# Graph layer: edge MLP, sum by destination, node MLP, layer norm

A Trainium2 kernel in Tile, and a series of changes to it. Each change is traced through the code, then its result is given.

The kernel computes node tables `A` and `B` in DRAM, the later part of `B` during the early steps, and walks 261 steps of up to six 128-edge tiles. In each step `edge_part` multiplies selection and edge rows into a PSUM tile `pc`, `node_part` adds the gathered source rows and applies Relu into `h`, and one step later `collect` sums `h` by destination into a 480-column window `ps`, with edge counts in `pn`. The list `UPD` splits the steps into K periods; at the end of each, `close` copies the window to SBUF, `carry` passes its overlap on, and `update` to `store` run the node MLP, residual, normalisation and output rows over the following steps. PSUM tags `pc` and `sums` have two slots each and `cnt` one; waits between engines are generated from the tracked reads and writes. `checks` sets `flag_i` when the input does not fit the windows, and then a slower general path recomputes everything.

## The inputs

The reference program's inputs, by name, type and shape:

~~~text
x: float32 [12500, 64]
src: int32 [200000]
dst: int32 [200000]
edge_attr_32: float32 [200000, 32]
L0_gnn_mW1: float32 [160, 128]
L0_gnn_mb1: float32 [128]
L0_gnn_mW2: float32 [128, 64]
L0_gnn_mb2: float32 [64]
L0_gnn_uW1: float32 [128, 128]
L0_gnn_ub1: float32 [128]
L0_gnn_uW2: float32 [128, 64]
L0_gnn_ub2: float32 [64]
~~~

## The kernel

This version passes the check below.

~~~python
from contextlib import ExitStack
import numpy as np
import concourse.bass as bass
import concourse.tile as tile
from concourse import mybir
from concourse.masks import make_identity
from concourse._compat import with_exitstack
F32 = mybir.dt.float32
I32 = mybir.dt.int32
AF = mybir.ActivationFunctionType
ALU = mybir.AluOpType
AX = mybir.AxisListType
ET = mybir.EngineType
P = 128
N, D, DE, DH = 12500, 64, 32, 128
E = 200000
EPS = 1e-5
NB = -(-N // P)
NPAD = NB * P
NT = -(-E // P)
SUB = 6
SUP = 12
NSUP = -(-NT // SUP)
NTP = NSUP * SUP
EPAD = NTP * P
NSUB = -(-NT // SUB)
WIN = 32
TPP = -(-NTP // P)
EBULK = TPP * P * P
PADDST = -100000
PADWIN = 1000000
EK, SK = (0, P - DE), (DE, DE + WIN)
ROWB = 9
XG = 10
NCH = 8
HB = NCH // 2
EARLY = NCH * P
GE = 26
BS = 11
UB = 4
NCOL = (-(-N // P) + UB) * P
UN = 448
UW = UN + WIN
ONE = D - 1
LS = 8
def shared(g):
    return next((n for n in (12, 6, 4, 3, 2) if n * 2 * N * P * (g + 1) <= (WIN - 8) * E * NSUP), 1)
def opener(t):
    return t - t % SUP % shared(t // SUP)
def listed(s):
    return sorted({opener(t) for t in range(s * SUB, (s + 1) * SUB)})
LISTS = [t for s in range(NSUP * SUP // SUB) for t in (listed(s) + [listed(s)[-1]] * LS)[:LS]]
XCOLS = NB * P
XBASE = 8320
U8 = mybir.dt.uint8
YBASE = XBASE + 4 * XCOLS
BEGIN, FINAL = 11, 255
RATES = 0.47, 0.42
SWING = 0.04
def progress(s, early=0.0):
    s = max(s + 1 - BEGIN, 0)
    return s * (RATES[0] + (RATES[1] - RATES[0]) * s / (2 * NSUB)) + (early if s else 0.0)
COPIED = []
for s in range(NSUB):
    while min(progress(s), progress(s, -SWING if s % 2 else SWING)) >= len(COPIED) + 1 and s + 3 < FINAL:
        COPIED.append(s + 3)
LAST = 4 * (N - 1)
ACTS, CHUNK = 68, 8
def updates():
    def node(s):
        return N * min(1.0, s * SUB * P / E) ** 2
    at = [0]
    for s in range(1, NSUB):
        if s > at[-1] and node(s + 1) - node(at[-1]) > UN - WIN:
            at.append(s)
    at = [a for a in at if a < NSUB - 32]
    steps = -(-(NSUB - 2 - at[-1]) // 4)
    return at + [at[-1] + -(-(NSUB - 2 - at[-1]) * (i + 1) // steps) for i in range(steps)]
UPD = updates()
UL = min(UB * P, -(-int(N * (1 - (UPD[-1] * SUB * P / E) ** 2) + WIN) // 64) * 64)
@with_exitstack
def gnn_kernel(ctx: ExitStack, tc: tile.TileContext, x1T, x, eT, e_rows, src, src_row, dst, dst_row, wlist, wrow, wnext, whalf,
               mW1, mb1, mW2, mb2, uW1, ub1, uW2, ub2, out):
    nc = tc.nc
    const = ctx.enter_context(tc.tile_pool(name="const", bufs=1))
    dram = ctx.enter_context(tc.tile_pool(name="dram", bufs=1, space=bass.MemoryType.DRAM))
    psum = ctx.enter_context(tc.tile_pool(name="psum", bufs=2, space=bass.MemoryType.PSUM))
    A = dram.tile([NPAD, DH], F32, name="tab_a")
    B = dram.tile([NPAD, DH], F32, name="tab_b")
    B0 = dram.tile([EARLY, DH], F32, name="tab_b0")
    BF = mybir.dt.bfloat16
    K = len(UPD)
    xtop = const.tile([P, XCOLS], F32, name="xtop")
    xbot = const.tile([P, XCOLS], F32, name="xbot")
    src_s = const.tile([P, NT], I32, name="src_s")
    wint = const.tile([1, len(LISTS)], I32, name="wint")
    past = const.tile([1, 1], F32, name="past")
    col_a = const.tile([P, 2, P, 2], I32, name="col_a")
    w1b = const.tile([P, DH], F32, name="w1b")
    b1 = const.tile([P, DH], F32, name="b1")
    sums_s = [const.tile([P, UW], F32, name=f"sums_s{k}") for k in range(2)]
    xw = [const.tile([P, UB * P], F32, name=f"xw{k}") for k in range(2)]
    hT = const.tile([DH, UB * P], F32, name="hTu")
    rhs = [const.tile([P, SUP // 2, DH], F32, name=f"rhs{k}") for k in range(2)]
    operand = [const.tile([P, SUP // 2, P], F32, name=f"l{k}") for k in range(3)]
    w1a = const.tile([P, DH], F32, name="w1a")
    w2 = const.tile([DH, D], F32, name="w2")
    b2c = const.tile([D, 1], F32, name="b2c")
    u1a = const.tile([D, DH], F32, name="u1a")
    uz = const.tile([P, DH], F32, name="uz")
    ub1_s = const.tile([DH, 1], F32, name="ub1_s")
    u2 = const.tile([DH, D], F32, name="u2")
    ux = const.tile([P, D], F32, name="ux")
    w2u = const.tile([DH, DH], F32, name="w2u")
    ident = const.tile([P, P], F32, name="ident")
    eps = const.tile([P, 1], F32, name="eps")
    ones = const.tile([P, 1], F32, name="ones")
    slot_i = const.tile([P, WIN], I32, name="slot_i")
    pidx_i = const.tile([P, 1], I32, name="pidx_i")
    pidx = const.tile([P, 1], F32, name="pidx")
    one = const.tile([P, 1], BF, name="one")
    zero_b = const.tile([P, UW], BF, name="zero_b")
    cpool = ctx.enter_context(tc.tile_pool(name="cpsum", bufs=1, space=bass.MemoryType.PSUM))
    cps = cpool.tile([P, WIN + SUP], F32, name="cps")
    slot = cps[:, :WIN]
    drc = const.tile([P, NT], F32, name="drc")
    flag_i = const.tile([1, 1], I32, name="flag_i")
    usup = const.tile([1, K], I32, name="usup")
    ustep = const.tile([1, K], I32, name="ustep")
    woff = const.tile([1, len(LISTS)], I32, name="woff")
    wh = const.tile([P, NTP // 2], I32, name="wh")
    wa = const.tile([SUP, NSUP], I32, name="wa")
    wb = const.tile([SUP, NSUP], I32, name="wb")
    rows = ctx.enter_context(tc.tile_pool(name="rows", bufs=ROWB))
    xg = {}
    def frees(s):
        a = (XG + 1) // 2 + s - XG - ROWB
        return min(2 * a + 1, XG - 1) if a < (XG + 1) // 2 else XG + a - (XG + 1) // 2
    def tiles(s):
        return range(s * SUB, min((s + 1) * SUB, NT))
    def gathered_tiles(s):
        return tiles(s)[:SUB - 2 * (s in COPIED)]
    def gather(s):
        if s >= XG or s % 2 == 0:
            buf = rows.tile([P, SUB, DH], F32, name="xg")
        else:
            buf = xg[s - 1][0]
        if s < XG:
            a = buf.rearrange("p k (b d) -> p (k b) d", d=D)[:, s % 2 * SUB:(s % 2 + 1) * SUB, :]
        else:
            a = buf.rearrange("p (b k) d -> p k b d", b=2)
        for i, t in enumerate(gathered_tiles(s)):
            nc.gpsimd.indirect_dma_start(
                out=a[:, i, :] if s < XG else a[:, i // 2, i % 2, :], out_offset=None, in_=A[:, :] if s >= XG else x[:, :],
                in_offset=bass.IndirectOffsetOnAxis(ap=src_s[:, t:t + 1], axis=0))
        xg[s] = buf, a
    with tc.tile_pool(name="sup", bufs=2) as sup, tc.tile_pool(name="work", bufs=2) as work, tc.manual_schedule():
        L, S, SB, xs, hs, pcs, sums = {}, {}, {}, {}, {}, {}, {}
        pt = psum.tile([P, SUB // 2, P], F32, name="pt", tag="sums")
        def loadd(g):
            l = operand[g % 3]
            o = g * SUP * P
            dv = dst_row[:, o:o + SUP * P].rearrange("o (k b e) -> o b k e", b=2, e=P)
            for b in range(2):
                q = SK[b]
                nc.sync.dma_start(l[q:q + WIN].bitcast(I32), dv[:, b].broadcast_to([WIN, SUP // 2, P]))
            L[g] = l
        def select(g, at=None):
            nt = min(SUP, NT - g * SUP)
            l = L[g]
            c = WIN + SUP // 2 * (g % 2)
            node = cps[:, c:c + SUP // 2]
            nc.vector.tensor_scalar(node, wh[:, g * SUP // 2:(g + 1) * SUP // 2], pidx, None, op0=ALU.add)
            for r in ([slice(0, P)] if g > 2 else [slice(q, q + WIN) for q in SK]):
                nc.vector.tensor_tensor(l[r], l[r].bitcast(I32),
                                        node[r].unsqueeze(2).broadcast_to([r.stop - r.start, SUP // 2, P]),
                                        op=ALU.is_equal)
            if at is not None:
                join(fetch(quota(at), CHUNK))
            s = sup.tile([P, SUP, WIN], F32, name="sel")
            nc.vector.tensor_tensor(s[:, :nt], slot.unsqueeze(1).broadcast_to([P, nt, WIN]),
                                    drc[:, g * SUP:g * SUP + nt].unsqueeze(2).broadcast_to([P, nt, WIN]),
                                    op=ALU.is_equal)
            S[g] = s
        def counts(g):
            SB[g] = S[g].bitcast(BF).rearrange("p k (w h) -> p k w h", h=2)
        def load(g):
            for b in range(2):
                q = EK[b]
                nc.sync.dma_start(L[g][q:q + DE], eT[g, b])
        def windows(s):
            g = s // (SUP // SUB)
            n = shared(g)
            r = rhs[g % 2]
            tab, last = (B0, EARLY - WIN) if g < GE else (B, N - 1)
            at = [t for t in listed(s) if t < NT]
            skip = sum(t < s * SUB for t in at)
            if skip == len(at):
                return
            _, ws = nc.values_load_multi_w_load_instructions(
                wint[0:1, s * LS:s * LS + len(at)], engines=[ET.SP], min_val=0, max_val=last,
                skip_runtime_bounds_check_because="destinations are node numbers")
            for t, w in list(zip(at, ws))[skip:]:
                k, b = divmod(t % SUP, 2) if n == 1 else (t % SUP // n, 0)
                if n == 1:
                    nc.sync.dma_start(r[SK[b]:SK[b] + WIN, k, :], tab[bass.ds(w, WIN), :])
                else:
                    nc.sync.dma_start(r[SK[0]:SK[1] + WIN, k, :],
                                      tab[bass.ds(w, WIN), :].unsqueeze(0).broadcast_to([2, WIN, DH]))
        def transpose(s):
            a = xg.pop(s)[1]
            xt = work.tile([P, SUB // 2, P], F32, name="xt", bufs=1)
            for k in range(SUB // 2):
                nc.tensor.transpose(pt[:, k, :], a[:, 2 * k:2 * k + 2].rearrange("p k d -> p (k d)"), ident)
            nc.scalar.copy(xt, pt)
            xs[s] = xt
        def columns_list():
            cols = work.tile([P, 2, 2, P], I32, name="cols", tag="tb")
            for r in range(2):
                n = min(P, NSUB - 1 - r * P)
                v = src_row[:, (r * P * SUB + SUB - 2) * P:]
                nc.sync.dma_start(cols[:n, r].rearrange("k b e -> k (b e)"),
                                  bass.AP(v.tensor, v.offset, [[SUB * P, n], [1, 2 * P]]))
                for b, base in enumerate((XBASE, YBASE)):
                    nc.vector.tensor_scalar(col_a[:n, r, :, b], cols[:n, r, b], 4.0, float(base), op0=ALU.mult, op1=ALU.add)
        x8, y8 = xtop.bitcast(U8), xbot.bitcast(U8)
        def portion(s, total, early=(0.0, 0.0)):
            found = []
            for j, c in enumerate(COPIED):
                lo, hi = (min(max(int((progress(s + d, early[d + 1]) - j) * total / 2 + 1e-6) * 2, 0), total) for d in (-1, 0))
                if lo < hi:
                    if c not in xc:
                        xc[c] = work.tile([P, P], F32, name="xc")
                    found.append((xc[c], c, lo, hi))
            return found
        def addresses(k, a, m, engine):
            _, v = nc.values_load_multi_w_load_instructions(
                col_a[k % P:k % P + 1, k // P].rearrange("k e b -> k (e b)")[:, 2 * a:2 * m], engines=[engine], min_val=XBASE,
                max_val=YBASE + LAST, skip_runtime_bounds_check_because="sources are node numbers")
            v = [w.with_bounds(min_val=base, max_val=base + LAST, guaranteed_mod_val=0, out_of_modulus=4)
                 for w, base in zip(v, (XBASE, YBASE) * (m - a))]
            return [(e, x8[:, bass.ds(v[2 * (e - a)] - XBASE, 4)], y8[:, bass.ds(v[2 * (e - a) + 1] - YBASE, 4)])
                    for e in range(a, m)]
        def share(todo, part, of):
            n = -(-len(todo) // of)
            todo = todo[part * n:part * n + n]
            while todo:
                o, k, a = todo[0]
                m = min(len([t for t in todo if t[1] == k]), CHUNK // 2)
                todo = todo[m:]
                yield o, k, a, a + 2 * m
        def singly(s, part, of):
            todo = [(o, k, e) for o, k, lo, hi in portion(s, ACTS) for e in range(lo, hi, 2)]
            for o, k, a, m in share(todo, part, of):
                for e, top, bot in addresses(k, a, m, ET.Activation):
                    nc.scalar.activation(o[:, e:e + 1], top.bitcast(F32), AF.Identity, bias=bot.bitcast(F32))
        def quota(s):
            if s not in quotas:
                early = [-SWING if (s + d) % 2 else SWING for d in (-1, 0)]
                quotas[s] = [(o, c, ACTS + e) for o, c, lo, hi in portion(s, P - ACTS, early) for e in range(lo, hi, 2)]
            return quotas[s]
        def fetch(todo, n):
            ready = []
            while todo and n:
                o, c, a = todo[0]
                m = min(len([t for t in todo if t[1] == c]), n // 2)
                del todo[:m]
                n -= 2 * m
                ready += [(o, *x) for x in addresses(c, a, a + 2 * m, ET.DVE)]
            return ready
        def join(ready):
            for o, e, top, bot in ready:
                nc.vector.tensor_tensor(o[:, e:e + 1].bitcast(I32), top.bitcast(I32), bot.bitcast(I32),
                                        op=ALU.bitwise_or)
        quotas = {}
        xc = {}
        def parts(n):
            if n == SUB:
                return [(slice(0, 2), SUB // 2)]
            return [(slice(b, b + 1), (n - b + 1) // 2) for b in range(2) if n > b]
        def edge_part(s):
            n = len(tiles(s))
            g, j = divmod(s, SUP // SUB)
            pc = psum.tile([P, 2, 4, DH], F32, name="pc")[:, :, :SUB // 2]
            for i in range(n):
                k, b = divmod(i, 2)
                q, m = 64 * b, j * SUB // 2 + k
                w = m if shared(g) == 1 else (j * SUB + i) // shared(g)
                copied = s in COPIED and i >= SUB - 2
                nc.tensor.matmul(pc[:, b, k, :], L[g][q:q + 64, m, :], rhs[g % 2][q:q + 64, w, :],
                                 start=s >= XG or k == 0, stop=s >= XG and not copied)
                if copied:
                    nc.tensor.matmul(pc[:, b, k, :], xc[s][q:q + 64], w1a[q:q + 64], start=False, stop=True)
            pcs[s] = pc
        def node_part(s):
            n = len(tiles(s))
            pc = pcs.pop(s)
            h = work.tile([P, 2, SUB // 2, DH], F32, name="h")
            if s < XG:
                xt = xs.pop(s)
                for i in range(n):
                    k, b = divmod(i, 2)
                    q = 64 * b
                    nc.tensor.matmul(pc[:, b, k, :], xt[q:q + 64, k, :], w1a[q:q + 64], start=False,
                                     stop=i + 2 >= n)
                nc.scalar.activation(h, pc, AF.Relu)
            else:
                a = xg.pop(s)[0].rearrange("p (b k) f -> p b k f", b=2)
                m = SUB // 2 - (s in COPIED)
                todo = quota(s)
                if n == SUB:
                    nc.vector.tensor_tensor(pc[:, :, :m], pc[:, :, :m], a[:, :, :m], op=ALU.add)
                    ready = fetch(todo, CHUNK - 2 * (s in COPIED))
                    nc.vector.tensor_scalar(h, pc, 0.0, None, op0=ALU.max)
                else:
                    for b, m in parts(n):
                        nc.vector.tensor_tensor(pc[:, b, :m], pc[:, b, :m], a[:, b, :m], op=ALU.add)
                        nc.vector.tensor_scalar(h[:, b, :m], pc[:, b, :m], 0.0, None, op0=ALU.max)
                    ready = []
                join(ready + fetch(todo, CHUNK))
            hs[s] = h
        def opened(u):
            ps = psum.tile([DH, UW], F32, name="sums")
            pn = psum.tile([1, UW], F32, name="cnt", bufs=1)
            nc.tensor.matmul(ps, zero_b[:, :P], zero_b, start=True, stop=False)
            sums[u] = ps, pn
        def collect(s):
            n = len(tiles(s))
            g, j = divmod(s, SUP // SUB)
            k0 = j * SUB
            u = period[s]
            ends = s == NSUB - 1 or period[s + 1] != u
            if s == 0 or period[s - 1] != u:
                opened(u)
            ps, pn = sums[u]
            h = hs.pop(s)
            at = [t for t in listed(s) if t < NT]
            _, ws = nc.values_load_multi_w_load_instructions(
                woff[0:1, s * LS:s * LS + len(at)], engines=[ET.PE], min_val=0, max_val=UW - WIN,
                skip_runtime_bounds_check_because="they are limited to this")
            ws = [ws[at.index(opener(t))] for t in tiles(s)]
            if s == 0 or period[s - 1] != u:
                nc.tensor.matmul(pn, zero_b[:, 0:1], zero_b, start=True, stop=False)
            for i in range(n):
                nc.tensor.matmul(pn[:, bass.ds(ws[i], WIN)], one, SB[g][:, k0 + i, :, 1], start=False,
                                 stop=ends and i == n - 1)
            for i in range(n):
                nc.tensor.matmul(ps[:, bass.ds(ws[i], WIN)], h[:, i % 2, i // 2, :], S[g][:, k0 + i, :],
                                 start=False, stop=ends and i == n - 1)
        def carry(u):
            d = nc.values_load(ustep[0:1, u:u + 1], engines=[ET.PE], min_val=0, max_val=UW - WIN,
                               skip_runtime_bounds_check_because="they are limited to this")
            ps, pn = sums[u]
            nc.tensor.matmul(ps[:, :WIN], ident, sums_s[(u - 1) % 2][:, bass.ds(d, WIN)], start=False, stop=False)
            nc.tensor.matmul(pn[:, :WIN], ident[:, 0:1], xw[(u - 1) % 2][:, bass.ds(d, WIN)], start=False, stop=False)
        def close(u):
            ps, pn = sums.pop(u)
            nc.scalar.copy(xw[u % 2][0:1, :UW], pn)
            nc.scalar.copy(sums_s[u % 2], ps)
        us = {}
        def width(u):
            return UN if u + 1 < K else UL
        def blocks(u):
            return UB if u + 1 < K else -(-UL // P)
        def columns(u):
            n0 = nc.values_load(usup[0:1, u:u + 1], engines=[ET.SP], min_val=0, max_val=N - 1,
                                skip_runtime_bounds_check_because="destinations are node numbers")
            nc.sync.dma_start(xw[u % 2][ONE:, :width(u)], x1T[:, bass.ds(n0, width(u))])
            us[u] = n0
        def update(u):
            n = width(u)
            pu = psum.tile([DH, UN], F32, name="pu", tag="pc")[:, :n]
            nc.tensor.matmul(pu, uz, xw[u % 2][:, :n], start=True, stop=False)
            nc.tensor.matmul(pu, w2u, sums_s[u % 2][:, :n], start=False, stop=True)
            pus[u] = pu
        def activated(u):
            nc.scalar.activation(hT[:, :width(u)], pus.pop(u), AF.Relu, bias=ub1_s)
        pus = {}
        def residual(u):
            py = psum.tile([P, UB, D], F32, name="py", tag="sums" if u + 2 == K else "pc")
            for i in range(blocks(u)):
                nc.tensor.matmul(py[:, i], xw[u % 2][:, i * P:(i + 1) * P], ux, start=i == 0, stop=False)
            for i in range(blocks(u)):
                nc.tensor.matmul(py[:, i], hT[:, i * P:(i + 1) * P], u2, start=False, stop=i + 1 == blocks(u))
            ys[u] = py
        def evacuate(u):
            y = work.tile([P, UB, D], F32, name="y")
            nc.scalar.copy(y, ys[u])
            ys[u] = y
        def statistics(u):
            st = work.tile([P, UB, nc.vector.BN_STATS_DIM], F32, name="st")
            mv = work.tile([P, UB, nc.vector.BN_AGGR_DIM], F32, name="mv")
            for i in range(blocks(u)):
                nc.vector.bn_stats(out=st[:, i], in_=ys[u][:, i])
            for i in range(blocks(u)):
                nc.vector.bn_aggr(out=mv[:, i], in_=st[:, i])
            mvs[u] = mv
        def deviation(u):
            sd = work.tile([P, UB], F32, name="sd")
            nc.scalar.activation(sd[:, :blocks(u)], mvs[u][:, :blocks(u), 1], AF.Sqrt, bias=eps)
            sds[u] = sd
        def norm(u):
            y, mv, sd = ys.pop(u), mvs.pop(u), sds.pop(u)
            rs = work.tile([P, UB], F32, name="rs")
            nc.vector.reciprocal(rs[:, :blocks(u)], sd[:, :blocks(u)])
            o = work.tile([P, UB, D], F32, name="y") if u + 1 == K else y
            for i in range(blocks(u)):
                nc.vector.tensor_scalar(o[:, i], y[:, i], mv[:, i, 0:1], rs[:, i:i + 1],
                                        op0=ALU.subtract, op1=ALU.mult)
            us[u] = (us[u], o)
        ys, mvs, sds = {}, {}, {}
        def store(u):
            n0, o = us.pop(u)
            nc.sync.dma_start(out[bass.ds(n0, blocks(u) * P), :].rearrange("(c p) d -> p c d", p=P), o[:, :blocks(u)])
        WCH = 1024
        def relative(a, b):
            wbc = work.tile([P, WCH], I32, name="wbc", tag="tb")
            nc.sync.dma_start(dst_s[:, a:b], dst[:, a:b])
            nc.sync.dma_start(wbc[:, :b - a], wrow[:, a:b].broadcast_to([P, b - a]))
            nc.vector.tensor_tensor(drc[:, a:b], dst_s[:, a:b], wbc[:, :b - a], op=ALU.subtract)
        def halves(a, b):
            for h in range(2):
                nc.sync.dma_start(wh[64 * h:64 * h + 64, a:b], whalf[h:h + 1, a:b].broadcast_to([64, b - a]))
        Av, Bv, B0v = (t.rearrange("(c p) f -> p c f", p=P) for t in (A, B, B0))
        full = NB // NCH * NCH * P
        xfull, yfull = (v[:, :full].rearrange("d (c i n) -> d c i n", i=NCH, n=P) for v in (xtop, xbot))
        xchunks = x1T[1:, :full].rearrange("d (c i n) -> d c i n", i=NCH, n=P)
        def spread(c):
            n = min(NCH, NB - c)
            return [(h, min(HB, n - HB * h)) for h in range(2) if n > HB * h]
        def columns_of(h, a, b, queue):
            m = min(b, NB // NCH)
            if m > a:
                queue.dma_start((yfull if h else xfull)[64 * h:64 * h + 64, a:m, HB * h:HB * h + HB],
                                xchunks[:, a:m, HB * h:HB * h + HB])
            if b > m and not h:
                queue.dma_start(xtop[:D, m * NCH * P:], x1T[1:, m * NCH * P:XCOLS])
        def others(a, b):
            nc.sync.dma_start(xfull[:D, a:b, HB:], xchunks[:, a:b, HB:])
            nc.sync.dma_start(yfull[D:, a:b, :HB], xchunks[:, a:b, :HB])
            if b == NB // NCH:
                nc.sync.dma_start(xbot[D:, full:], x1T[1:, full:XCOLS])
        def zeros(i, n):
            w = XCOLS // n
            for t in (xtop[D:], xbot[:D]):
                nc.scalar.activation(t[:, i * w:(i + 1) * w], ident[:D, 0:1].broadcast_to([D, w]), AF.Copy, scale=0.0)
        def products(c, w):
            pb = psum.tile([P, 2, HB, DH], F32, name="pb", tag="pc")
            for i in range(HB):
                for h, m in spread(c):
                    if i < m:
                        nc.tensor.matmul(pb[:, h, i, :], (xbot if h else xtop)[64 * h:64 * h + 64, (c + HB * h + i) * P:(c + HB * h + i + 1) * P],
                                         w[64 * h:64 * h + 64], start=True, stop=True)
            return pb, work.tile([P, 2, HB, DH], F32, name="tb")
        def chunk_a(c):
            pb, tb = products(c, w1a)
            for h, m in spread(c):
                if h:
                    nc.vector.tensor_copy(tb[:, h, :m], pb[:, h, :m])
                else:
                    nc.scalar.copy(tb[:, h, :m], pb[:, h, :m])
            n = min(NCH, NB - c)
            nc.scalar.dma_start(Av[:, c:c + n, :], tb.rearrange("p h i f -> p (h i) f")[:, :n])
        def chunk_b(c, into):
            pb, tb = products(c, w1b)
            n = min(NCH, NB - c)
            pf, tf = (t.rearrange("p h i f -> p (h i) f")[:, :n] for t in (pb, tb))
            nc.vector.tensor_tensor(tf, pf, b1.unsqueeze(1).broadcast_to([P, n, DH]), op=ALU.add)
            for v in into:
                nc.sync.dma_start(v[:, c:c + n, :], tf)
        def offsets():
            nc.vector.memset(usup[:, 0:1], 0)
            wv = wint.rearrange("o (s t) -> o s t", t=LS)
            ov = woff.rearrange("o (s t) -> o s t", t=LS)
            k = 0
            while k < K:
                end = UPD[k + 1:] + [NSUB]
                d = end[0] - UPD[k]
                n = 1
                while k + n < K and k and end[n] - UPD[k + n] == d:
                    n += 1
                if k:
                    nc.vector.tensor_copy(usup[:, k:k + n], wv[:, UPD[k]:UPD[k] + (n - 1) * d + 1:d, 0])
                w, o = (v[:, UPD[k]:UPD[k] + n * d].rearrange("o (n d) t -> o n (d t)", n=n) for v in (wv, ov))
                nc.vector.tensor_tensor(o, w, usup[:, k:k + n].unsqueeze(2).broadcast_to([1, n, d * LS]),
                                        op=ALU.subtract)
                k += n
            nc.vector.tensor_tensor(ustep[:, 1:], usup[:, 1:], usup[:, :-1], op=ALU.subtract)
            for v in (woff[:, :NSUB * LS], ustep[:, 1:]):
                nc.vector.tensor_scalar(v, v, 0.0, float(UW - WIN), op0=ALU.max, op1=ALU.min)
        dst_s = drc.bitcast(I32)
        nc.scalar.dma_start(src_s[:, :64], src[:, :64])
        for h in range(2):
            nc.sync.dma_start(w1a[64 * h:64 * h + D], mW1[0:D, :])
        for a, b in ((0, 1), (1, 3), (3, 7), (7, 13)):
            columns_of(0, a, b, nc.sync)
            columns_of(1, a, b, nc.scalar)
        nc.scalar.dma_start(src_s[:, 64:], src[:, 64:])
        make_identity(nc, ident)
        nc.gpsimd.iota(slot_i, pattern=[[1, WIN]], base=0, channel_multiplier=0)
        nc.gpsimd.iota(pidx_i, pattern=[[0, 1]], base=-SK[0], channel_multiplier=1)
        nc.gpsimd.iota(pidx_i[64:], pattern=[[0, 1]], base=64 - SK[1], channel_multiplier=1)
        for s in range(XG):
            gather(s)
        nc.vector.tensor_copy(slot, slot_i)
        nc.vector.tensor_copy(pidx, pidx_i)
        nc.vector.memset(one, 1.0)
        nc.vector.memset(zero_b, 0.0)
        for t in (*xw, hT):
            nc.vector.memset(t, 0.0)
        nc.sync.dma_start(b1, mb1.rearrange("(o f) -> o f", o=1).broadcast_to([P, DH]))
        for h in range(2):
            nc.sync.dma_start(w1b[64 * h:64 * h + D], mW1[D:2 * D, :])
        nc.sync.dma_start(wint, wlist)
        halves(0, 4 * SUP)
        loadd(0)
        loadd(1)
        for r in rhs:
            for o in EK:
                nc.sync.dma_start(r[o:o + DE], mW1[2 * D:, :].unsqueeze(1).broadcast_to([DE, SUP // 2, DH]))
        for k, c in enumerate(range(0, NB, NCH)):
            chunk_a(c)
            if k == 0:
                chunk_b(0, [B0v, Bv])
            if k == 2:
                w0 = wint[:, :GE * SUP // SUB * LS]
                nc.vector.tensor_scalar(past, w0[:, GE * SUP // SUB * LS - 1:], float(EARLY - WIN), None, op0=ALU.is_gt)
                nc.vector.tensor_scalar(w0, w0, float(EARLY - WIN), None, op0=ALU.min)
                windows(0)
                windows(1)
            if k == 4:
                relative(0, 8 * SUP)
            if k == 6:
                offsets()
            if k == 9:
                select(0)
                load(0)
                counts(0)
        def rest(s):
            if 3 <= s < 9 and s % 2:
                others((s - 3) // 2 * 4, (s - 3) // 2 * 4 + 4)
            if 3 <= s < 11:
                zeros(s - 3, 8)
            if s == 9:
                columns_list()
            if s == 1:
                relative(8 * SUP, 8 * SUP + WCH)
            elif s == 2:
                relative(8 * SUP + WCH, NT)
                halves(4 * SUP, NTP // 2)
            elif s == BS:
                nc.sync.dma_start(wa, wrow.rearrange("o (p c) -> (o p) c", c=NSUP))
                nc.sync.dma_start(wb, wnext.rearrange("o (p c) -> (o p) c", c=NSUP))
                nc.scalar.dma_start(w2, mW2)
                nc.scalar.dma_start(u1a, uW1[D:2 * D, :])
                nc.scalar.dma_start(b2c, mb2.rearrange("(f o) -> f o", o=1))
                nc.vector.memset(uz[:D], 0.0)
                nc.vector.memset(ux[:D], 0.0)
                nc.vector.memset(eps, EPS)
                nc.vector.memset(ones, 1.0)
                nc.vector.tensor_copy(ux[D:], ident[D:, D:])
                nc.scalar.dma_start(uz[D:], uW1[0:D, :])
                nc.scalar.dma_start(ux[ONE:ONE + 1], ub2.rearrange("(o f) -> o f", o=1))
                nc.scalar.dma_start(ub1_s, ub1.rearrange("(f o) -> f o", o=1))
                nc.scalar.dma_start(u2, uW2)
            elif s == BS + 2:
                weights()
                checks()
        def weights():
            pw = psum.tile([D, DH], F32, name="pw", tag="pc")
            nc.tensor.transpose(pw, w2, ident)
            w2T = work.tile([D, DH], F32, name="w2T", bufs=1)
            nc.vector.tensor_copy(w2T, pw)
            pw2 = psum.tile([DH, DH], F32, name="pw2", tag="pc")
            nc.tensor.matmul(pw2, w2T, u1a, start=True, stop=True)
            nc.vector.tensor_copy(w2u, pw2)
            pw3 = psum.tile([1, DH], F32, name="pw3", tag="pc")
            nc.tensor.matmul(pw3, b2c, u1a, start=True, stop=True)
            nc.vector.tensor_copy(uz[0:1, :], pw3)
        def checks():
            mm = work.tile([P, 4], F32, name="mm", bufs=1)
            r = E - (NT - 1) * P
            nc.vector.tensor_reduce(mm[:, 0:1], drc, AX.X, ALU.max)
            nc.vector.tensor_reduce(mm[:, 1:2], drc[:, :NT - 1], AX.X, ALU.min)
            nc.vector.tensor_tensor(mm[:r, 1:2], mm[:r, 1:2], drc[:r, NT - 1:], op=ALU.min)
            back = work.tile([SUP, NSUP], F32, name="back", bufs=1)
            nc.vector.tensor_tensor(back, wb, wa, op=ALU.is_lt)
            nc.vector.memset(mm[:, 2:3], 0.0)
            nc.vector.tensor_reduce(mm[:SUP, 2:3], back, AX.X, ALU.add)
            nc.vector.tensor_scalar(mm[:, 0:1], mm[:, 0:1], float(WIN - 1), None, op0=ALU.is_gt)
            nc.vector.tensor_scalar(mm[:, 1:2], mm[:, 1:2], 0.0, None, op0=ALU.is_lt)
            nc.vector.tensor_reduce(mm[:, 3:4], mm[:, 0:3], AX.X, ALU.add)
            pf = psum.tile([1, 1], F32, name="pf", tag="pc")
            nc.tensor.matmul(pf, mm[:, 3:4], ones, start=True, stop=True)
            uf = work.tile([1, K + 1], F32, name="uf", bufs=1)
            nc.vector.tensor_copy(uf[:, :K], usup)
            nc.vector.memset(uf[:, K:], float(N))
            gap = work.tile([1, K + 1], F32, name="gap", bufs=1)
            nc.vector.tensor_tensor(gap[:, :K], uf[:, 1:], uf[:, :-1], op=ALU.subtract)
            nc.vector.tensor_scalar(gap[:, :K - 1], gap[:, :K - 1], float(UN), None, op0=ALU.is_gt)
            nc.vector.tensor_scalar(gap[:, K - 1:K], gap[:, K - 1:K], float(min(UN, UL)), None, op0=ALU.is_gt)
            nc.vector.tensor_copy(gap[:, K:], past)
            bad = work.tile([1, 1], F32, name="bad", bufs=1)
            nc.vector.tensor_reduce(bad, gap, AX.X, ALU.add)
            nc.vector.tensor_tensor(flag_i, pf, bad, op=ALU.add)
        due = {(UPD[u + 1] if u + 1 < K else NSUB) + 1: u for u in range(K)}
        last = NSUB + 1
        period = [max(u for u in range(K) if UPD[u] <= s) for s in range(NSUB)]
        transpose(0)
        edge_part(0)
        gathered = XG
        chunks = list(range(NCH, NB, NCH))
        for s in range(last + 2):
            g, j = divmod(s, SUP // SUB)
            while gathered < NSUB and frees(gathered) < s:
                gather(gathered)
                gathered += 1
            tail = due.get(s - 1) == K - 1
            def earlier(n):
                return next((u for d, u in due.items() if u + 2 < K and s - d == n and (n < 2 or u + 3 < K)), None)
            if tail:
                norm(K - 1)
            if s + 2 < NSUB:
                windows(s + 2)
            if s == UPD[K - 1]:
                for stage in (evacuate, statistics, deviation, norm, store):
                    stage(K - 3)
                collect(s - 1)
                for stage in (close, update, activated, residual, evacuate):
                    stage(K - 2)
            if s == UPD[K - 1] + 1:
                for stage in (statistics, deviation, norm, store):
                    stage(K - 2)
            if s < NSUB:
                node_part(s)
            for stage, n in ((evacuate, 2), (statistics, 3), (deviation, 4), (norm, 5)):
                if earlier(n) is not None:
                    stage(earlier(n))
            if 1 <= s <= NSUB and s != UPD[K - 1]:
                collect(s - 1)
            if s + 1 in due and s != UPD[K - 1]:
                close(due[s + 1])
            if j == 0 and g + 1 < NSUP:
                select(g + 1, s)
                load(g + 1)
                counts(g + 1)
            if j == 1 and g + 2 < NSUP:
                loadd(g + 2)
            if chunks and s >= BS and chunks[0] < NCH + NB * (s + 1 - BS) / (SUP // SUB * (GE - 1) - BS):
                chunk_b(chunks.pop(0), [Bv])
            if s in due and due[s] + 1 < K:
                carry(due[s] + 1)
            if s in due and due[s] + 2 != K:
                update(due[s])
            if s + 1 < NSUB:
                if s + 1 < XG:
                    transpose(s + 1)
                edge_part(s + 1)
            if earlier(1) is not None:
                residual(earlier(1))
            if due.get(s) == K - 1:
                activated(K - 1)
                residual(K - 1)
                statistics(K - 1)
                deviation(K - 1)
            if s + 2 in due:
                columns(due[s + 2])
            rest(s)
            while s < NSUB and quota(s):
                join(fetch(quota(s), CHUNK))
            singly(s, 0, 1)
            if s in due and due[s] + 2 < K:
                activated(due[s])
            if tail:
                store(K - 1)
            if earlier(5) is not None:
                store(earlier(5))
    flag = nc.values_load(flag_i[0:1, 0:1], min_val=0, max_val=2 * EBULK,
                          skip_runtime_bounds_check_because="a count of edges")
    with tc.If(flag > 0), tc.tile_pool(name="gen", bufs=1) as up:
        b2 = up.tile([P, D], F32, name="b2")
        nc.sync.dma_start(b2, mb2.rearrange("(o f) -> o f", o=1).broadcast_to([P, D]))
        ub2_s = up.tile([P, D], F32, name="ub2_s")
        nc.sync.dma_start(ub2_s, ub2.rearrange("(o f) -> o f", o=1).broadcast_to([P, D]))
        u1 = up.tile([P, DH], F32, name="u1")
        nc.sync.dma_start(u1[:D], uW1[D:2 * D, :])
        nc.sync.dma_start(u1[D:], uW1[0:D, :])
        agg = dram.tile([NPAD + P, D], F32, name="agg")
        ZCH = 11
        zero = up.tile([P, ZCH * D], F32, name="zero")
        nc.vector.memset(zero, 0.0)
        for c in range(0, (NPAD + P) // P, ZCH):
            nc.sync.dma_start(agg.rearrange("(p t) d -> p t d", p=P)[:, c:c + ZCH], zero.rearrange("p (t d) -> p t d", d=D))
        wab = up.tile([P, DH], F32, name="wab")
        nc.sync.dma_start(wab, mW1[:2 * D, :])
        we = up.tile([DE, DH], F32, name="we")
        nc.sync.dma_start(we, mW1[2 * D:, :])
        down_i = up.tile([P, P], I32, name="down_i")
        nc.gpsimd.iota(down_i, pattern=[[-1, P]], base=P, channel_multiplier=0)
        down = up.tile([P, P], F32, name="down")
        nc.vector.tensor_copy(down, down_i)
        part_i = up.tile([P, 1], I32, name="part_i")
        nc.gpsimd.iota(part_i, pattern=[[0, 1]], base=NPAD, channel_multiplier=1)
        spare = up.tile([P, 1], F32, name="spare")
        nc.vector.tensor_copy(spare, part_i)
        first = up.tile([P, 1], F32, name="first")
        nc.vector.tensor_scalar(first, spare, -1.0, float(NPAD + P), op0=ALU.mult, op1=ALU.add)
        with tc.For_i(0, NT, 1) as t:
            ix = up.tile([P, 2], I32, name="ix")
            nc.sync.dma_start(ix[:, 0:1], src[:, bass.ds(t, 1)])
            nc.sync.dma_start(ix[:, 1:2], dst[:, bass.ds(t, 1)])
            di = up.tile([P, P], I32, name="di")
            nc.sync.dma_start(di, dst_row[:, bass.ds(t * P, P)].broadcast_to([P, P]))
            er = up.tile([P, DE], F32, name="er")
            nc.sync.dma_start(er, e_rows[bass.ds(t * P, P), :])
            real = up.tile([P, 1], F32, name="real")
            nc.vector.tensor_scalar(real, ix[:, 1:2], 0.0, None, op0=ALU.is_ge)
            safe = up.tile([P, 1], F32, name="safe")
            nc.vector.tensor_scalar(safe, ix[:, 1:2], 0.0, None, op0=ALU.max)
            di2 = up.tile([P, 1], I32, name="di2")
            nc.vector.tensor_copy(di2, safe)
            rows = up.tile([P, 2, D], F32, name="rows")
            for k, i in ((0, ix[:, 0:1]), (1, di2[:, 0:1])):
                nc.gpsimd.indirect_dma_start(out=rows[:, k, :], out_offset=None, in_=x[:, :],
                                             in_offset=bass.IndirectOffsetOnAxis(ap=i, axis=0))
            px = psum.tile([P, P], F32, name="px", tag="sums")
            nc.tensor.transpose(px, rows.rearrange("p k d -> p (k d)"), ident)
            xx = up.tile([P, P], F32, name="xx")
            nc.vector.tensor_copy(xx, px)
            pe = psum.tile([DE, P], F32, name="pe", tag="sums")
            nc.tensor.transpose(pe, er, ident)
            ee = up.tile([DE, P], F32, name="ee")
            nc.vector.tensor_copy(ee, pe)
            pc = psum.tile([P, DH], F32, name="pcg", tag="pc")
            nc.tensor.matmul(pc, xx, wab, start=True, stop=False)
            nc.tensor.matmul(pc, ee, we, start=False, stop=True)
            hb = up.tile([P, DH], F32, name="hb")
            nc.vector.tensor_tensor(hb, pc, b1, op=ALU.add)
            h = up.tile([P, DH], F32, name="hg")
            nc.scalar.activation(h, hb, AF.Relu)
            sel = up.tile([P, P], F32, name="selg")
            nc.vector.tensor_tensor(sel, di, ix[:, 1:2].broadcast_to([P, P]), op=ALU.is_equal)
            wd = up.tile([P, P], F32, name="wd")
            nc.vector.tensor_tensor(wd, sel, down, op=ALU.mult)
            m = up.tile([P, 1], F32, name="m")
            nc.vector.tensor_reduce(m, wd, AX.X, ALU.max)
            lead = up.tile([P, 1], F32, name="lead")
            nc.vector.tensor_tensor(lead, m, first, op=ALU.is_equal)
            nc.vector.tensor_tensor(lead, lead, real, op=ALU.mult)
            row = up.tile([P, 1], F32, name="row")
            nc.vector.tensor_tensor(row, safe, spare, op=ALU.subtract)
            nc.vector.tensor_tensor(row, row, lead, op=ALU.mult)
            io = up.tile([P, 1], I32, name="io")
            nc.vector.tensor_tensor(io, row, spare, op=ALU.add)
            ph = psum.tile([P, P], F32, name="phg", tag="cnt", bufs=1)
            nc.tensor.matmul(ph, h, sel, start=True, stop=True)
            mT = up.tile([P, P], F32, name="mT")
            nc.scalar.copy(mT, ph)
            po = psum.tile([P, D], F32, name="po", tag="sums")
            nc.tensor.matmul(po, sel, b2, start=True, stop=False)
            nc.tensor.matmul(po, mT, w2, start=False, stop=True)
            msg = up.tile([P, D], F32, name="msg")
            nc.vector.tensor_copy(msg, po)
            nc.gpsimd.indirect_dma_start(
                out=agg[:, :], out_offset=bass.IndirectOffsetOnAxis(ap=io[:, 0:1], axis=0),
                in_=msg, in_offset=None, compute_op=ALU.add)
        with tc.For_i(0, NB, 1) as c:
            ax = up.tile([P, 2, D], F32, name="ax")
            nc.sync.dma_start(ax[:, 0, :], agg[bass.ds(c * P, P), :])
            nc.sync.dma_start(ax[:, 1, :], x[bass.ds(c * P, P), :])
            pa = psum.tile([P, P], F32, name="pa", tag="sums")
            nc.tensor.transpose(pa, ax.rearrange("p k d -> p (k d)"), ident)
            aT = up.tile([P, P], F32, name="aT")
            nc.vector.tensor_copy(aT, pa)
            ph = psum.tile([DH, P], F32, name="phu", tag="pc")
            nc.tensor.matmul(ph, u1, aT, start=True, stop=True)
            hT = up.tile([DH, P], F32, name="hT")
            nc.scalar.activation(hT, ph, AF.Relu, bias=ub1_s)
            pu = psum.tile([P, D], F32, name="pug", tag="sums")
            nc.tensor.matmul(pu, hT, u2, start=True, stop=True)
            y = up.tile([P, D], F32, name="y")
            nc.vector.tensor_tensor(y, ax[:, 1], pu, op=ALU.add)
            nc.vector.tensor_tensor(y, y, ub2_s, op=ALU.add)
            st = up.tile([P, nc.vector.BN_STATS_DIM], F32, name="st")
            nc.vector.bn_stats(out=st, in_=y)
            mv = up.tile([P, nc.vector.BN_AGGR_DIM], F32, name="mv")
            nc.vector.bn_aggr(out=mv, in_=st)
            sd = up.tile([P, 1], F32, name="sd")
            nc.scalar.activation(sd, mv[:, 1:2], AF.Sqrt, bias=eps)
            rs = up.tile([P, 1], F32, name="rs")
            nc.vector.reciprocal(rs, sd)
            o = up.tile([P, D], F32, name="o")
            nc.vector.tensor_scalar(o, y, mv[:, 0:1], rs, op0=ALU.subtract, op1=ALU.mult)
            nc.sync.dma_start(out[bass.ds(c * P, P), :], o)
def kernel(x, src, dst, edge_attr_32, L0_gnn_mW1, L0_gnn_mb1, L0_gnn_mW2, L0_gnn_mb2,
           L0_gnn_uW1, L0_gnn_ub1, L0_gnn_uW2, L0_gnn_ub2):
    import concourse.bacc as bacc
    from concourse.bass_utils import run_bass_kernel_spmd
    x, src, dst, edge = (np.asarray(a) for a in (x, src, dst, edge_attr_32))
    xp = np.zeros((NPAD, D), x.dtype)
    xp[:N] = x
    xc = np.zeros((1 + D, NCOL), x.dtype)
    xc[0] = 1
    xc[1:, :N] = x.T
    sp = np.zeros(EPAD, src.dtype)
    sp[:E] = src
    dp = np.full(EBULK, PADDST, dst.dtype)
    dp[:E] = dst
    wp = np.full((1, NTP + 1), PADWIN, dst.dtype)
    ws = [opener(t) if t < NT else t for t in range(NTP + 1)]
    wp[0, :NT] = dst[::P]
    wp = wp[:, ws]
    ep = np.zeros((EPAD, DE), edge.dtype)
    ep[:E] = edge
    arrays = {
        "x1T": xc, "x": xp,
        "eT": ep.reshape(NSUP, SUP // 2, 2, P, DE).transpose(0, 2, 4, 1, 3), "e_rows": ep,
        "src": sp.reshape(-1, P).T[:, :NT],
        "src_row": sp.reshape(1, -1),
        "dst": dp[:EPAD].reshape(-1, P).T[:, :NT],
        "dst_row": dp.reshape(1, EBULK),
        "wlist": wp[:, LISTS],
        "wrow": wp[:, :NTP], "wnext": wp[:, 1:],
        "whalf": wp[0, :NTP].reshape(-1, 2).T,
        "mW1": L0_gnn_mW1, "mb1": L0_gnn_mb1, "mW2": L0_gnn_mW2, "mb2": L0_gnn_mb2,
        "uW1": L0_gnn_uW1, "ub1": L0_gnn_ub1, "uW2": L0_gnn_uW2, "ub2": L0_gnn_ub2,
    }
    arrays = {f"in_{k}": np.ascontiguousarray(v) for k, v in arrays.items()}
    nc = bacc.Bacc("TRN2", target_bir_lowering=False, num_devices=1, dynamic_dma_scratch_size=8192)
    args = [nc.dram_tensor(k, v.shape, mybir.dt.from_np(v.dtype), kind="ExternalInput").ap()
            for k, v in arrays.items()]
    args.append(nc.dram_tensor("out_0", (NCOL, D), F32, kind="ExternalOutput").ap())
    with tile.TileContext(nc) as tc:
        gnn_kernel(tc, *args)
    r = run_bass_kernel_spmd(nc, [arrays], core_ids=[0])
    return r.results[0]["out_0"][:N]
~~~

## The check

Each version is built for the chip and then run in the instruction-level simulator with its race detector on. The run must end, and the outputs must be finite and agree with the reference within bounds. A version can fail by a data race (a PSUM bank conflict among them), a semaphore race, a deadlock, NaN or inf, wrong values, a read of memory that it has not written, or a refusal by the build. The simulator fills memory that was never written with NaN and refuses most reads of bytes that still belong to an earlier tile. Tile gives a tile its slot at its first write; tiles of one tag take their slots in the order in which the code first writes them, while other ready work may be reordered; a deadlock over slots is found when the kernel is built.

## Change 1, to the kernel above

~~~diff
--- before.py
+++ after.py
@@ -73,11 +73,9 @@
     for s in range(1, NSUB):
         if s > at[-1] and node(s + 1) - node(at[-1]) > UN - WIN:
             at.append(s)
-    at = [a for a in at if a < NSUB - 32]
-    steps = -(-(NSUB - 2 - at[-1]) // 4)
-    return at + [at[-1] + -(-(NSUB - 2 - at[-1]) * (i + 1) // steps) for i in range(steps)]
+    return at
 UPD = updates()
-UL = min(UB * P, -(-int(N * (1 - (UPD[-1] * SUB * P / E) ** 2) + WIN) // 64) * 64)
+UL = min(UB, -(-int(N * (1 - (UPD[-1] * SUB * P / E) ** 2) + WIN) // P)) * P
 @with_exitstack
 def gnn_kernel(ctx: ExitStack, tc: tile.TileContext, x1T, x, eT, e_rows, src, src_row, dst, dst_row, wlist, wrow, wnext, whalf,
                mW1, mb1, mW2, mb2, uW1, ub1, uW2, ub2, out):
@@ -339,14 +337,14 @@
                 woff[0:1, s * LS:s * LS + len(at)], engines=[ET.PE], min_val=0, max_val=UW - WIN,
                 skip_runtime_bounds_check_because="they are limited to this")
             ws = [ws[at.index(opener(t))] for t in tiles(s)]
+            for i in range(n):
+                nc.tensor.matmul(ps[:, bass.ds(ws[i], WIN)], h[:, i % 2, i // 2, :], S[g][:, k0 + i, :],
+                                 start=False, stop=ends and i == n - 1)
             if s == 0 or period[s - 1] != u:
                 nc.tensor.matmul(pn, zero_b[:, 0:1], zero_b, start=True, stop=False)
             for i in range(n):
                 nc.tensor.matmul(pn[:, bass.ds(ws[i], WIN)], one, SB[g][:, k0 + i, :, 1], start=False,
                                  stop=ends and i == n - 1)
-            for i in range(n):
-                nc.tensor.matmul(ps[:, bass.ds(ws[i], WIN)], h[:, i % 2, i // 2, :], S[g][:, k0 + i, :],
-                                 start=False, stop=ends and i == n - 1)
         def carry(u):
             d = nc.values_load(ustep[0:1, u:u + 1], engines=[ET.PE], min_val=0, max_val=UW - WIN,
                                skip_runtime_bounds_check_because="they are limited to this")
@@ -355,13 +353,13 @@
             nc.tensor.matmul(pn[:, :WIN], ident[:, 0:1], xw[(u - 1) % 2][:, bass.ds(d, WIN)], start=False, stop=False)
         def close(u):
             ps, pn = sums.pop(u)
+            nc.scalar.copy(sums_s[u % 2], ps)
             nc.scalar.copy(xw[u % 2][0:1, :UW], pn)
-            nc.scalar.copy(sums_s[u % 2], ps)
         us = {}
         def width(u):
             return UN if u + 1 < K else UL
         def blocks(u):
-            return UB if u + 1 < K else -(-UL // P)
+            return UB if u + 1 < K else UL // P
         def columns(u):
             n0 = nc.values_load(usup[0:1, u:u + 1], engines=[ET.SP], min_val=0, max_val=N - 1,
                                 skip_runtime_bounds_check_because="destinations are node numbers")
@@ -370,18 +368,17 @@
         def update(u):
             n = width(u)
             pu = psum.tile([DH, UN], F32, name="pu", tag="pc")[:, :n]
-            nc.tensor.matmul(pu, uz, xw[u % 2][:, :n], start=True, stop=False)
-            nc.tensor.matmul(pu, w2u, sums_s[u % 2][:, :n], start=False, stop=True)
+            nc.tensor.matmul(pu, w2u, sums_s[u % 2][:, :n], start=True, stop=False)
+            nc.tensor.matmul(pu, uz, xw[u % 2][:, :n], start=False, stop=True)
             pus[u] = pu
         def activated(u):
             nc.scalar.activation(hT[:, :width(u)], pus.pop(u), AF.Relu, bias=ub1_s)
         pus = {}
         def residual(u):
-            py = psum.tile([P, UB, D], F32, name="py", tag="sums" if u + 2 == K else "pc")
+            py = psum.tile([P, UB, D], F32, name="py", tag="pc")
             for i in range(blocks(u)):
-                nc.tensor.matmul(py[:, i], xw[u % 2][:, i * P:(i + 1) * P], ux, start=i == 0, stop=False)
-            for i in range(blocks(u)):
-                nc.tensor.matmul(py[:, i], hT[:, i * P:(i + 1) * P], u2, start=False, stop=i + 1 == blocks(u))
+                nc.tensor.matmul(py[:, i], xw[u % 2][:, i * P:(i + 1) * P], ux, start=True, stop=False)
+                nc.tensor.matmul(py[:, i], hT[:, i * P:(i + 1) * P], u2, start=False, stop=True)
             ys[u] = py
         def evacuate(u):
             y = work.tile([P, UB, D], F32, name="y")
@@ -442,8 +439,8 @@
                 nc.sync.dma_start(xbot[D:, full:], x1T[1:, full:XCOLS])
         def zeros(i, n):
             w = XCOLS // n
-            for t in (xtop[D:], xbot[:D]):
-                nc.scalar.activation(t[:, i * w:(i + 1) * w], ident[:D, 0:1].broadcast_to([D, w]), AF.Copy, scale=0.0)
+            nc.vector.memset(xtop[D:, i * w:(i + 1) * w], 0.0)
+            nc.vector.memset(xbot[:D, i * w:(i + 1) * w], 0.0)
         def products(c, w):
             pb = psum.tile([P, 2, HB, DH], F32, name="pb", tag="pc")
             for i in range(HB):
@@ -617,28 +614,19 @@
                 gathered += 1
             tail = due.get(s - 1) == K - 1
             def earlier(n):
-                return next((u for d, u in due.items() if u + 2 < K and s - d == n and (n < 2 or u + 3 < K)), None)
+                return next((u for d, u in due.items() if u + 1 < K and s - d == n - (u + 2 == K and n > 2)), None)
             if tail:
                 norm(K - 1)
             if s + 2 < NSUB:
                 windows(s + 2)
-            if s == UPD[K - 1]:
-                for stage in (evacuate, statistics, deviation, norm, store):
-                    stage(K - 3)
-                collect(s - 1)
-                for stage in (close, update, activated, residual, evacuate):
-                    stage(K - 2)
-            if s == UPD[K - 1] + 1:
-                for stage in (statistics, deviation, norm, store):
-                    stage(K - 2)
             if s < NSUB:
                 node_part(s)
             for stage, n in ((evacuate, 2), (statistics, 3), (deviation, 4), (norm, 5)):
                 if earlier(n) is not None:
                     stage(earlier(n))
-            if 1 <= s <= NSUB and s != UPD[K - 1]:
+            if 1 <= s <= NSUB:
                 collect(s - 1)
-            if s + 1 in due and s != UPD[K - 1]:
+            if s + 1 in due:
                 close(due[s + 1])
             if j == 0 and g + 1 < NSUP:
                 select(g + 1, s)
@@ -650,7 +638,7 @@
                 chunk_b(chunks.pop(0), [Bv])
             if s in due and due[s] + 1 < K:
                 carry(due[s] + 1)
-            if s in due and due[s] + 2 != K:
+            if s in due:
                 update(due[s])
             if s + 1 < NSUB:
                 if s + 1 < XG:
@@ -669,7 +657,7 @@
             while s < NSUB and quota(s):
                 join(fetch(quota(s), CHUNK))
             singly(s, 0, 1)
-            if s in due and due[s] + 2 < K:
+            if s in due and due[s] + 1 < K:
                 activated(due[s])
             if tail:
                 store(K - 1)
~~~

The final short node updates and their special sequence are removed, so the last update but one joins the ordinary schedule, with `UL` rounded to whole blocks, `py` moved to tag `pc`, matmuls reordered and zeroing moved to the vector engine. Two things are to be checked: whether `UL` covers every remaining node and fits `pu` and `sums_s`, and whether `py` releases its `pc` slot before `edge_part` needs it.

`UPD` now ends 249, 253, 257 and K is 33. `node(257)` is 12174, so 326 nodes remain; with `WIN` added that is 357, three blocks, and `UL` is 384. The tile `pu` has 448 columns, `sums_s` 480, `xw` and `hT` 512, so 384 fits everywhere. `store(K - 1)` writes rows from about 12174 to 12557, past `N` and inside `NCOL` = 13056.

Update K-2 is due at step 258. There `node_part(258)` has read its tile, and `pu` and the tile of `edge_part(259)` take the two `pc` slots; `activated` frees `pu` at the end of the step. At 259 `node_part` frees a slot, so `edge_part(260)` and `py` fit. At 260 `evacuate` frees `py`. For earlier updates `evacuate` stands ahead of `edge_part(s + 1)` in the step.

The shift in `earlier` puts `store(K - 2)` at 262, ahead of `store(K - 1)` at 263. In `update` the first product still starts the same columns. In `residual` each block's start clears the written-bits of the whole bank but not its data, and the blocks before it already have both products. The memsets write the same zeros.

Verdict: it passes the check.

Result: the version passed the check.

## Change 2, to the kernel above

~~~diff
--- before.py
+++ after.py
@@ -617,14 +617,12 @@
                 gathered += 1
             tail = due.get(s - 1) == K - 1
             def earlier(n):
-                return next((u for d, u in due.items() if u + 2 < K and s - d == n and (n < 2 or u + 3 < K)), None)
+                return next((u for d, u in due.items() if u + 2 < K and s - d == n), None)
             if tail:
                 norm(K - 1)
             if s + 2 < NSUB:
                 windows(s + 2)
             if s == UPD[K - 1]:
-                for stage in (evacuate, statistics, deviation, norm, store):
-                    stage(K - 3)
                 collect(s - 1)
                 for stage in (close, update, activated, residual, evacuate):
                     stage(K - 2)
~~~

The change drops the early finishing of update `K - 3` at `s == UPD[K - 1]` and lets `earlier` schedule its evacuation, statistics, normalisation and store at the ordinary steps. Two things are to be checked: whether `update(K - 2)` can obtain a `pc` slot while `py` of `K - 3` awaits `evacuate`, and whether stores to overlapping rows of `out` still occur in update order.

At step 259, `UPD[K - 1]`, both `pc` slots are taken: one by the tile of `edge_part(259)`, one by `py` of K-3 from step 258. `update(K - 2)` stands in the code before the readers of both. `node_part(259)` needs only earlier matmuls and gathers, so it is ready work that can go ahead; its last read frees a slot for `pu`. No circle forms.

`UPD` ends 252, 256, 259, so K-3 is due at 257. Through `earlier(5)` its `norm` and `store` now fall at step 262. The block under `if s == UPD[K - 1] + 1:` still issues `store(K - 2)` at step 260. Both write `out`, and the one later in the code lands last.

Each of these two stores writes 512 rows; the row numbers here are those that `node` estimates. K-3 begins at `node(252)` = 11705 and reaches 12216; K-2 begins at `node(256)` = 12080. Rows 12080 to 12216 are therefore overwritten by K-3, whose sums were closed after step 255 and lack the messages of steps 256 onward. `store(K - 1)` starts at 12364 and leaves these rows wrong.

Verdict: it gives wrong values.

Result: the version gave wrong values.

~~~text
output 0 (12500, 64): relative error 1.017e-01 (under 2e-2 is asked for); farthest at (12102, 7): -3.4501395225524902 for 0.8418101072311401
~~~

## Change 3, on top of change 1

~~~diff
--- before.py
+++ after.py
@@ -304,18 +304,14 @@
                 nc.scalar.activation(h, pc, AF.Relu)
             else:
                 a = xg.pop(s)[0].rearrange("p (b k) f -> p b k f", b=2)
-                m = SUB // 2 - (s in COPIED)
-                todo = quota(s)
-                if n == SUB:
-                    nc.vector.tensor_tensor(pc[:, :, :m], pc[:, :, :m], a[:, :, :m], op=ALU.add)
-                    ready = fetch(todo, CHUNK - 2 * (s in COPIED))
-                    nc.vector.tensor_scalar(h, pc, 0.0, None, op0=ALU.max)
-                else:
-                    for b, m in parts(n):
-                        nc.vector.tensor_tensor(pc[:, b, :m], pc[:, b, :m], a[:, b, :m], op=ALU.add)
-                        nc.vector.tensor_scalar(h[:, b, :m], pc[:, b, :m], 0.0, None, op0=ALU.max)
-                    ready = []
-                join(ready + fetch(todo, CHUNK))
+                if s in COPIED:
+                    m = SUB // 2 - 1
+                    nc.vector.tensor_tensor(h[:, :, :m], pc[:, :, :m], a[:, :, :m], op=ALU.add)
+                    nc.scalar.activation(h[:, :, :m], h[:, :, :m], AF.Relu)
+                    nc.scalar.activation(h[:, :, m:], pc[:, :, m:], AF.Relu)
+                for b, m in parts(n) if s not in COPIED else []:
+                    nc.vector.tensor_tensor(h[:, b, :m], pc[:, b, :m], a[:, b, :m], op=ALU.add)
+                    nc.scalar.activation(h[:, b, :m], h[:, b, :m], AF.Relu)
             hs[s] = h
         def opened(u):
             ps = psum.tile([DH, UW], F32, name="sums")
~~~

For gathered steps, `node_part` now adds `pc` and the gathered rows into `h`, applies Relu on the scalar engine, and leaves `quota(s)` to the later loop and `select`. Two things are to be checked: whether every column of `xc[c]` is joined before `edge_part(c)` reads it, and whether every part of `h` that `collect` reads is written, from finished `pc` values, for copied and partial steps.

The list from `quota(s)` is cached in `quotas`, and `fetch` removes entries as it takes them. The loop `while s < NSUB and quota(s):` empties whatever `select` leaves, in every step below `NSUB`. A step c enters `COPIED` as s + 3 only when both forms of `progress(s)` have reached its index plus one, so the last of its 60 joined columns is written by the end of step c-3, and `singly` has written the last of its 68 by then too. `edge_part(c)` is issued in step c-1, after both.

`collect` reads `h[:, i % 2, i // 2, :]` for i below n. For a copied step m is 2: k = 0 and 1 come from `pc` plus the gathered rows, and k = 2 from `pc` alone, whose product with `xc` is already accumulated. Otherwise `parts(6)` covers both halves with three each, and `parts(3)` gives two and one, matching the tiles of step 260.

The scalar engine's read of `pc` stands behind its Relu of `h`, which waits for the vector add, so on that strict FIFO the two engines' reads of one bank do not meet.

Verdict: it passes the check.

Result: the version passed the check.
